# A change to a kernel

A Trainium2 kernel in raw Bass. Each change is traced through the code before it is run; then its result is given, and at the end why.

## The inputs

From the reference program:

~~~python
kernel_name = 'mk_decoder_preln_d4_seqx_r8_8ab293'
~~~

The reference program's inputs, by name, type and shape:

~~~text
x: float32 [2, 512, 128]
ctx_768: float32 [2, 32, 96]
L0_attn_Wq: float32 [128, 128]
L0_attn_Wk: float32 [128, 128]
L0_attn_Wv: float32 [128, 128]
L0_attn_Wo: float32 [128, 128]
L0_attn_q_scale: float32 [16]
L0_attn_k_scale: float32 [16]
L0_xattn_Wq: float32 [128, 128]
L0_xattn_bq: float32 [128]
L0_xattn_Wk: float32 [96, 128]
L0_xattn_bk: float32 [128]
L0_xattn_Wv: float32 [96, 128]
L0_xattn_bv: float32 [128]
L0_xattn_Wo: float32 [128, 128]
L0_xattn_bo: float32 [128]
L0_ffn_W_router: float32 [128, 4]
L0_ffn_W1: float32 [4, 128, 512]
L0_ffn_b1: float32 [4, 512]
L0_ffn_Wo: float32 [512, 128]
L0_ffn_bo: float32 [128]
L0_ffn_ln_gamma: float32 [128]
L0_ffn_ln_beta: float32 [128]
L1_attn_Wq: float32 [128, 128]
L1_attn_bq: float32 [128]
L1_attn_Wk: float32 [128, 128]
L1_attn_bk: float32 [128]
L1_attn_Wv: float32 [128, 128]
L1_attn_bv: float32 [128]
L1_attn_Wo: float32 [128, 128]
L1_attn_norm_w: float32 [8]
L1_xattn_Wq: float32 [128, 512]
L1_xattn_Wk: float32 [96, 512]
L1_xattn_Wv: float32 [96, 512]
L1_xattn_Wo: float32 [512, 128]
L1_xattn_bo: float32 [128]
L1_ffn_router_w: float32 [128, 9]
L1_ffn_router_b: float32 [9]
L1_ffn_w1: float32 [8, 128, 512]
L1_ffn_w2: float32 [8, 512, 128]
L2_attn_mask: bool [256, 256]
L2_attn_Wq: float32 [128, 128]
L2_attn_Wk: float32 [128, 128]
L2_attn_Wv: float32 [128, 128]
L2_attn_Wout: float32 [128, 128]
L2_xattn_Wq: float32 [128, 128]
L2_xattn_Wk: float32 [128, 96]
L2_xattn_Wv: float32 [128, 96]
L2_xattn_Wo: float32 [128, 128]
L2_xattn_bo: float32 [128]
L2_ffn_w_gate: float32 [512, 128]
L2_ffn_w_up: float32 [512, 128]
L2_ffn_w_down: float32 [128, 512]
L3_attn_qw: float32 [128, 128]
L3_attn_kw: float32 [128, 128]
L3_attn_vw: float32 [128, 128]
L3_attn_ow: float32 [128, 128]
L3_xattn_Wq: float32 [128, 128]
L3_xattn_bq: float32 [128]
L3_xattn_Wk: float32 [96, 128]
L3_xattn_bk: float32 [128]
L3_xattn_Wv: float32 [96, 128]
L3_xattn_bv: float32 [128]
L3_xattn_Wo: float32 [128, 128]
L3_xattn_bo: float32 [128]
L3_ffn_router_w: float32 [16, 128]
L3_ffn_router_bias: float32 [16]
L3_ffn_bank_mag: float32 [16, 128, 256]
L3_ffn_bank_freq: float32 [16, 128, 256]
L3_ffn_bank_phase: float32 [16, 256]
L3_ffn_bank_down: float32 [16, 256, 128]
L3_ffn_norm_w: float32 [128]
~~~

## The kernel

This version passes the check below. Parts that the changes do not touch are left out, as marked.

~~~python
import concourse.bass as bass
from concourse import mybir
from contextlib import ExitStack
F32 = mybir.dt.float32
BF16 = mybir.dt.bfloat16
ACT = mybir.ActivationFunctionType
ALU = mybir.AluOpType
AXIS = mybir.AxisListType
P = 128
BATCH, SEQ, D = 2, 512, 128
TILES = BATCH * SEQ // P
TPB = SEQ // P
BANK = 512
LN_EPS = 1e-5
HEADS, DH = 16, 8
GH = 4
HG = HEADS // GH
GROUPS = BATCH * HG
SLOTS = 2 * GH
PARTS = 6
SHIFT = PARTS * DH
STACK = 64
NEG = -1e30
KEYS, CTX_D = 32, 96
MAGIC = 12582912.0
BIG_INDEX = 1000.0
def spread(ap, axis, n):
    ap = ap.unsqueeze(axis)
    shape = list(ap.shape)
    shape[axis] = n
    return ap.to_broadcast(shape)
class Signal:
    def __init__(self, handle):
        self.handle, self.base = handle, 0
    def at(self, n):
        return n + self.base
    def close(self, total):
        self.base += total
class Chain:
    def __init__(self, engine, signal):
        self.engine, self.paced, self.count = engine, signal, 0
# ... lines 42 to 44 left out
    def finish(self):
        self.engine.wait_ge(self.paced.handle, self.paced.at(self.count))
# ... lines 47 to 49 left out
class Core:
# ... lines 51 to 57 stand in the diff
        self.stats = self.sbuf("bn_stats", [P, TILES, 6], F32)
# ... lines 59 to 61 left out
        self.minus_half = self.sbuf("minus_half", [P, 1], F32)
        self.ones = self.sbuf("ones", [P, P], F32)
        self.psum = ctx.enter_context(nc.psum_tensor("psum", [P, 8, BANK], F32))
        self.bank = [self.psum[:, i, :] for i in range(8)]
    def sbuf(self, name, shape, dt):
        return self.ctx.enter_context(self.nc.sbuf_tensor(name, shape, dt))
    def sig(self, name):
        if name not in self.signals:
            self.signals[name] = Signal(self.ctx.enter_context(self.nc.semaphore(name)))
        return self.signals[name]
def norm_vector(core, dve):
# ... lines 73 to 75 left out
    for half in range(BATCH):
# ... lines 77 to 86 left out
    for half in range(BATCH):
        dve.wait_ge(rstd.handle, rstd.at(half + 1))
        for t in range(half * TPB, (half + 1) * TPB):
            dve.tensor_scalar(core.xn[:, t, :], x[:, t, :], mv[:, t, 0:1], core.rstd[:, t:t + 1],
                              ALU.subtract, ALU.mult).then_inc(xn.handle, 1)
def norm_gpsimd(core, pool):
    var_eps, rstd = core.sig("ln_var_eps"), core.sig("ln_rstd")
    for half in range(BATCH):
        part = slice(half * TPB, (half + 1) * TPB)
# ... lines 96 to 104 stand in the diff
        if t % TPB == TPB - 1:
            last.then_inc(xnT_ps.handle, 1)
def norm_scalar(core, act):
    xnT_ps, xnT = core.sig("ln_xnT_ps"), core.sig("ln_xnT")
    for half in range(BATCH):
        act.wait_ge(xnT_ps.handle, xnT_ps.at(half + 1))
        act.copy(core.xnT[:, half * SEQ:(half + 1) * SEQ], core.bank[half][:, :]).then_inc(xnT.handle, 1)
def norm_close(core):
    for name, total in (("ln_stats", TILES), ("ln_aggr", TILES), ("ln_var_eps", BATCH), ("ln_rstd", BATCH),
                        ("ln_xn", TILES), ("ln_xnT_ps", BATCH), ("ln_xnT", BATCH)):
# ... lines 115 to 117 left out
        self.name, self.kind, self.causal, self.scale = name, kind, causal, scale
# ... lines 119 to 121 left out
def self_attention_project(core, cfg, w, w_sem, qk, v):
    nc = core.nc
    sig = core.sig
    proj, evac, norm_in, norm_out = sig("sa_proj"), sig("sa_evac"), sig("sa_norm_in"), sig("sa_norm_out")
    chain = sig("dve_chain")
    xnT, squared, tabled = sig("ln_xnT"), sig("sa_squared"), sig("sa_tabled")
# ... lines 128 to 131 left out
        norm2 = sbuf("norm2", [P, GROUPS * TPB, SLOTS])
        norm1 = sbuf("norm1", [P, GROUPS * TPB, SLOTS])
# ... lines 134 to 161 left out
        def sum_squares(dve, link, b):
            if cfg.kind == "silu":
                link(dve.tensor_tensor(squares[:, of(b)], rows[:, of(b)], rows[:, of(b)], ALU.mult))
            else:
                dve.wait_ge(squared.handle, squared.at(b + 1))
            link(dve.tensor_reduce(factor[:, of(b), :], squares[:, of(b)], AXIS.X, ALU.add))
            if cfg.kind == "silu":
                last = dve.tensor_scalar(norm2[:, of(b), :], factor[:, of(b), :], 1e-34, None, ALU.max)
            else:
                last = dve.tensor_scalar(norm2[:, of(b), :], factor[:, of(b), :], 1.0 / DH, 2.0 ** -23,
                                         ALU.mult, ALU.add)
            last.then_inc(norm_in.handle, 1)
# ... lines 174 to 265 left out
    if cfg.kind in ("silu", "square"):
# ... lines 267 to 272 left out
def square_heads(core, cfg, qk, v, attn):
    nc, sig = core.nc, core.sig
    softmax = cfg.kind != "square"
    stack_k, stack_q, k_ps, q_ps = sig("sa_stack_k"), sig("sa_stack_q"), sig("sa_turned"), sig("sa_turned_first")
# ... lines 277 to 279 left out
    exp_done, masked, pv_done = sig("weights_exp"), sig("sa_masked"), sig("sa_pv")
# ... lines 281 to 285 left out
    U = 2 * TPB
# ... lines 287 to 294 left out
        stack = [sbuf(f"stack{i}", [P, TPB, SLOTS, STACK], BF16) for i in range(2)]
        parts = sbuf("parts", [P, 3, TPB, SLOTS, DH], BF16)
        rest = sbuf("rest", [P, TPB, SLOTS, DH])
# ... lines 298 to 300 left out
        kT = sbuf("kT", [P, 3, 2, 2, SEQ], BF16)
        qT = sbuf("qT", [P, 3, 2, SEQ], BF16)
# ... lines 303 to 340 left out
        def stack_keys(dve, p, parts, done):
            h, m, lo = parts[:, 0], parts[:, 1], parts[:, 2]
            for i, part in enumerate((h, h, h, m, m, lo)):
                dve.tensor_copy(stack[p][:, :, GH:SLOTS, i * DH:(i + 1) * DH], part[:, :, GH:SLOTS, :])\
                   .then_inc(done.handle, 1)
        def stack_queries(engine, p, parts, done):
            h, m, lo = parts[:, 0], parts[:, 1], parts[:, 2]
            if softmax:
                engine.memset(stack[p][:, :, 0:GH, SHIFT:SHIFT + 3], 0.0).then_inc(done.handle, 1)
            for i, part in enumerate((h, m, lo, h, m, h)):
                engine.tensor_copy(stack[p][:, :, 0:GH, i * DH:(i + 1) * DH], part[:, :, 0:GH, :])\
                      .then_inc(done.handle, 1)
        def take_v(pool, g, p):
            if not (isinstance(g, int) and g < 2):
                wait_alone(pool, pv_done, (g - 1) * TPB)
            pool.tensor_copy(v_now[p][:, :, :, 0:DH],
                             v[:, bass.ds(g, 1), :, :].rearrange("p o t (h d) -> p (o t) h d", d=DH))\
                .then_inc(v_ready.handle, 1)
        def make_stack(pool, g, p):
            steps = [(g - 1) * CHAINED]
            def link(instruction):
                instruction.then_inc(pool_chain.handle, 1)
                steps[0] += 1
                wait_alone(pool, pool_chain, steps[0])
# ... lines 365 to 399 left out
        def scores(pe, g, i, first=False):
# ... lines 401 to 495 left out
        def copy_keys(act, g):
            act.wait_ge(k_ps.handle, k_ps.at(g + 1))
            for half in range(2):
                rows = slice(half * STACK, (half + 1) * STACK)
                act.copy(kT[rows, bass.ds(g % 3, 1), half, :, :].rearrange("p o a s -> p (o a) s"),
                         transposed(7)[rows, :, :]).then_inc(k_ready.handle, 1)
        def copy_queries(act, g):
            act.wait_ge(q_ps.handle, q_ps.at(g + 1))
            act.copy(qT[:, bass.ds(g % 3, 1), :, :].rearrange("p o a s -> p (o a) s"), transposed(7))\
               .then_inc(q_ready.handle, 1)
# ... lines 506 to 666 left out
    for s, total in ((stack_k, LAST * PARTS), (stack_q, LAST * Q_READY), (first_k, PARTS), (first_q, Q_READY),
                     (k_ps, GROUPS), (q_ps, GROUPS),
                     (k_ready, 2 * GROUPS), (q_ready, GROUPS), (st_done, GROUPS * U), (exp_done, GROUPS * U),
                     (pv_done, GROUPS * TPB), (o_copied, GROUPS), (o_ps, GROUPS), (o_done, GROUPS),
                     (v_ready, GROUPS), (filled, 8), (zeroed, 6), (pool_chain, LAST * CHAINED)):
        s.close(total)
    if softmax:
        for s, total in ((s_done, GROUPS * S), (max_done, GROUPS * S), (shift, GROUPS), (q2_ps, GROUPS),
                         (q2_ready, GROUPS), (inv_done, GROUPS)):
            s.close(total)
# ... lines 677 to 689 stand in the diff
    laid_out = [sig(f"streamed{i}") for i in range(3)]
    ring_full, max_done, shift = sig("sa_ring"), sig("sa_max"), sig("sa_shift")
    q2_ready, st_done, stack_q = sig("sa_q2"), sig("scores_ps"), sig("sa_stack_q")
    exp_done, masked, pv_done = sig("weights_exp"), sig("sa_masked"), sig("sa_pv")
# ... lines 694 to 697 left out
    U = 2 * TPB
    S = 12 if cfg.causal else 16
# ... lines 700 to 706 stand in the diff
    SLOW = cfg.kind != "plain"
    E = GH
    stacks = nc.dram_tensor(f"{cfg.name}_stacks", (GROUPS // 2, 2, PARTS, 2, P // 4, SEQ), BF16).ap()
    PLACES = (((0, 3, 1), (3, 2, 1), (5, 1, 1)), ((1, 3, 2), (2, 2, 2), (0, 1, 1)))
    with ExitStack() as ctx:
        def sbuf(name, shape, dt=F32):
            return ctx.enter_context(nc.sbuf_tensor(f"{cfg.name}_{name}", shape, dt))
        scratch = sbuf("scratch", [P, TPB * 2 * P]) if SLOW else None
        norm2, norm1, factor = [sbuf(name, [P, TILES * 2 * HEADS]) if cfg.kind == "silu" else None
# ... lines 716 to 718 left out
        stack = [sbuf(f"stack{i}", [P, TPB, 2, 2, 2, STACK], BF16) for i in range(2)]
        key_stack = sbuf("key_stack", [P, TPB, 2, 2, 2, STACK], BF16)
        key_rest = [sbuf(f"key_rest{i}", [P, TPB, GH, DH]) for i in range(2)]
        rest = [sbuf(f"rest{i}", [P, TPB, GH, DH]) for i in range(2)]
        v_now = [sbuf(f"v_now{i}", [P, TPB, GH, 32]) for i in range(2)]
        kT, qT = core.kT, core.qT
# ... lines 725 to 730 left out
        def score_steps():
            steps = []
            for qt in range(TPB):
                width = (qt + 1) * P if cfg.causal else SEQ
# ... lines 735 to 737 left out
        def steps_at(g, u):
            if u <= 3:
                first, last = [AHEAD + n * (S - AHEAD) // 3 for n in (u - 1, u)]
                return [(g + 1, i) for i in range(first, last)] if g + 1 <= LAST else []
            first, last = [n * AHEAD // (U - 3) for n in (u - 4, u - 3)]
            return [(g + 2, i) for i in range(first, last)] if g + 2 <= LAST else []
        def ring_order():
            order = [("scores", 0, i) for i in range(S)] + [("k", 1, 0), ("q", 1, 0)]
            order += [("scores", 1, i) for i in range(BEFORE_Q2)] + [("q2", 0, 0)]
            order += [("scores", 1, i) for i in range(BEFORE_Q2, AHEAD)]
# ... lines 748 to 755 stand in the diff
                        order.append(("q2", g + 1, 0))
            return order + [("out", LAST, 0)]
        order = ring_order()
        place = {item: n for n, item in enumerate(order)}
        def ring_bank(item):
            return core.bank[RING[place[item] % 3]]
        def wait_emptied(pe, item):
            if place[item] < 3:
                return
            kind, g, i = order[place[item] - 3]
# ... lines 766 to 788 left out
        def two_bytes(bank):
            return bank[:, :].bitcast(BF16).rearrange("p (a s) -> p a s", a=2)
# ... lines 791 to 807 left out
        def few_of(b):
            return slice(b * TPB * 2 * HEADS, (b + 1) * TPB * 2 * HEADS)
# ... lines 810 to 812 left out
        def sum_squares(dve, link, b):
            dve.wait_ge(evac.handle, evac.at(2 * TPB * (b + 1)))
            squares = by_channel(scratch[:, :])
            total = factor[:, few_of(b)].rearrange("p (x e) -> p x e", e=E)
            link(dve.tensor_tensor(scratch[:, :], flat[:, of(b)], flat[:, of(b)], ALU.mult))
            for half in (DH // 2, DH // 4):
                link(dve.tensor_tensor(squares[:, :, 0:half, :], squares[:, :, 0:half, :],
                                       squares[:, :, half:2 * half, :], ALU.add))
            link(dve.tensor_tensor(total, squares[:, :, 0, :], squares[:, :, 1, :], ALU.add))
            dve.tensor_scalar(norm2[:, few_of(b)], factor[:, few_of(b)], 1e-34, None, ALU.max)\
               .then_inc(norm_in.handle, 1)
# ... lines 824 to 838 left out
        def rotate(dve, link, b, n):
            def pairs(a):
# ... lines 841 to 857 left out
        def finish_heads(dve, link, b, n):
            if cfg.kind == "silu":
                scale_heads(dve, link, b, n)
            elif cfg.kind == "rope":
# ... lines 862 to 892 stand in the diff
            high, mid, low = [stack[g // 2 % 2][:, :, g % 2, :, :, SHIFT + i].rearrange("p t a h -> p t (a h)")
                              for i in range(3)]
            link(pool.tensor_scalar(top, top, -1.0, None, ALU.mult))
            link(pool.tensor_copy(high, top))
            link(pool.tensor_tensor(left, top, high, ALU.subtract))
            link(pool.tensor_copy(mid, left))
            pool.tensor_tensor(low, left, mid, ALU.subtract).then_inc(shift.handle, 1)
        def take_v(pool, g):
            pool.wait_ge(evac.handle, evac.at(2 * TPB * (g // HG + 1)))
            if g >= 2:
                pool.wait_ge(pv_done.handle, pv_done.at((g - 1) * TPB))
            pool.tensor_copy(v_now[g % 2][:, :, :, 0:DH], v[:, g, :, :].rearrange("p t (h d) -> p t h d", d=DH))\
                .then_inc(v_ready.handle, 1)
# ... lines 906 to 911 left out
        def pool_group(pool, link, g):
            for u in range(1, U + 1):
# ... lines 914 to 917 left out
                if cfg.causal and u == U and g < LAST:
                    mask_weights(pool, g + 1, 0)
                if u == 2 and g < LAST:
# ... lines 921 to 931 stand in the diff
                          start=True, stop=True).then_inc(proj.handle, 1)
        def turn(pe, p):
            wait_ready(pe, p // 2)
            if p == 1:
                pe.wait_ge(evac.handle, evac.at(2 * (TPB + 1)))
            else:
                wait_emptied(pe, ("turn", p, 0))
            for t in range(TPB):
                last = pe.transpose(turned_bank(p)[:, t * P:(t + 1) * P], qk[:, p, t, :], core.ident)
            last.then_inc(turned.handle if p == 1 else ring_full.handle, 1)
        def transpose_stacks(pe, out, a, g, done):
# ... lines 943 to 945 left out
            last.then_inc(done.handle, 1)
        def first_T(pe):
# ... lines 948 to 961 stand in the diff
        def scores(pe, g, i):
            item = ("scores", g, i)
# ... lines 964 to 970 stand in the diff
                    pe.wait_ge(laid_out[g // 2 % 3].handle, laid_out[g // 2 % 3].at(LAYOUTS * 16))
            wait_emptied(pe, item)
            half = heads[0] % 2
            tile = dict(tile_position=(half * STACK, 0))
# ... lines 975 to 1020 left out
        def tensor_group(pe, g):
            for u in range(1, U + 1):
                if u < U:
                    scores_T(pe, g, u)
                elif g < LAST:
# ... lines 1026 to 1033 stand in the diff
                    output_T(pe, g - 1)
                if u == 6 and g < LAST:
# ... lines 1036 to 1038 left out
        def weights(act, g, u):
            kt, pair = divmod(u, 2)
            act.wait_ge(st_done.handle, st_done.at(g * U + u + 1))
# ... lines 1042 to 1045 left out
            act.activation(probs[(g * TPB + kt) % 3][:, 2 * pair:2 * pair + 2, q_from:SEQ],
                           core.psum[:, b0:b0 + 2, 0:SEQ - q_from], ACT.Exp, scale=cfg.scale)\
               .then_inc(exp_done.handle, 1)
        def evacuate(act):
            func = ACT.Silu if cfg.kind == "silu" else ACT.Copy
            for t in range(TILES):
                b, tb = divmod(t, TPB)
                act.wait_ge(proj.handle, proj.at(t + 1))
                ps = core.bank[2 + t % 4]
                act.activation(qk[:, 2 * b:2 * b + 2, tb, :], ps[:, 0:256].rearrange("p (a c) -> p a c", a=2), func)\
# ... lines 1056 to 1065 stand in the diff
            else:
                wait_filled(act, ("turn", p, 0))
            if p == 3:
                act.wait_ge(parts_out.handle, parts_out.at(16 * 6))
            act.copy(split[:, p % 2, 0, :], turned_bank(p)[:, :]).then_inc(high_done.handle, 1)
# ... lines 1071 to 1080 stand in the diff
        def copy_output(act, g):
            act.wait_ge(pv_done.handle, pv_done.at((g + 1) * TPB))
            act.copy(oT[:, :], core.bank[6][:, :]).then_inc(o_copied.handle, 1)
        def scalar_group(act, g):
            for u in range(1, U):
# ... lines 1086 to 1095 stand in the diff
                weights(act, g + 1, 0)
        def take_rest(dve, p):
            if p > 1:
                wait_filled(dve, ("turn", p, 0))
            dve.wait_ge(high_done.handle, high_done.at(p))
            dve.tensor_tensor(remains[p % 2][:, :], turned_bank(p)[:, :], split[:, p % 2, 0, :], ALU.subtract)\
               .then_inc(rest_done.handle, 1)
        def take_low(dve, p):
            dve.wait_ge(mid_done.handle, mid_done.at(p))
            dve.tensor_tensor(split[:, p % 2, 2, :], remains[p % 2][:, :], split[:, p % 2, 1, :], ALU.subtract)\
               .then_inc(low_done.handle, 1)
# ... lines 1107 to 1110 left out
        def maxima(dve, g, i):
            item = ("scores", g, i)
            qt, heads, width = score_steps()[i]
# ... lines 1114 to 1127 left out
        def vector_group(dve, link, g):
# ... lines 1129 to 1140 stand in the diff
            @block.sync
            def _(sp):
                for p in range(1, GROUPS // 2):
                    for n, made in enumerate((high_done, mid_done, low_done)):
                        sp.wait_ge(made.handle, made.at(p))
                        store_part(sp, p, n)
                    sp.wait_ge(parts_out.handle, parts_out.at(16 * 6 * p))
                    if p == 3:
                        sp.wait_ge(st_done.handle, st_done.at(2 * U))
                    lay_out(sp, p)
            @block.gpsimd
            def _(pool):
# ... lines 1153 to 1163 stand in the diff
                    pool.memset(a, value).then_inc(filled.handle, 1)
                for p in range(2):
                    pool.memset(v_now[p][:, :, :, DH:32], 0.0).then_inc(filled.handle, 1)
# ... lines 1167 to 1175 stand in the diff
                    mask_weights(pool, 0, 0)
                for g in range(GROUPS):
                    pool_group(pool, link, g)
# ... lines 1179 to 1186 stand in the diff
                    scores(pe, 0, i)
                second_T(pe)
                for i in range(BEFORE_Q2):
# ... lines 1190 to 1198 left out
            @block.scalar
# ... lines 1200 to 1208 stand in the diff
                for g in range(GROUPS):
# ... lines 1210 to 1212 left out
            def _(dve):
                norm_vector(core, dve)
# ... lines 1215 to 1228 stand in the diff
                        take_low(dve, 1)
# ... lines 1230 to 1232 left out
                for g in range(GROUPS):
                    vector_group(dve, link, g)
# ... lines 1235 to 1251 stand in the diff
        s.close(total)
    if cfg.causal:
        masked.close(GROUPS * U)
def self_attention_out(core, cfg, w, attn):
    nc, sig = core.nc, core.sig
    ps, attnT_ready, done, added = sig("out_turned"), sig("xa_o"), sig("out_ps"), sig("out_added")
    with nc.sbuf_tensor(f"{cfg.name}_attnT", [P, TILES * P], F32) as attnT, nc.Block() as block:
# ... lines 1259 to 1293 left out
def self_attention(core, cfg, w, w_sem):
    with core.nc.sbuf_tensor(f"{cfg.name}_qk", [P, GROUPS // cfg.side, TPB, cfg.side * SLOTS * DH], F32) as qk, \
            core.nc.sbuf_tensor(f"{cfg.name}_v", [P, GROUPS, TPB, GH * DH], F32) as v, \
            core.nc.sbuf_tensor(f"{cfg.name}_attn", [P, TILES * HG, GH * DH], F32) as attn:
# ... lines 1298 to 1311 left out
        at, self.cols = 0, {}
        for part, width in (("wq", self.inner), ("wo", self.inner), ("bo", D), ("bq", self.chunks),
                            ("bk", self.chunks), ("bv", self.inner)):
# ... lines 1315 to 1324 left out
def prepare_context(core, cfgs, w, w_sem, ctx_w, ctx_sem):
    nc, sig = core.nc, core.sig
# ... lines 1327 to 1329 left out
    at = BATCH * KEYS + BATCH * P
    wk, wv = {}, {}
    for cfg in cfgs:
# ... lines 1333 to 1336 left out
    for cfg in cfgs:
# ... lines 1338 to 1343 left out
    with nc.sbuf_tensor("cx_k_rows", [P, len(cfgs), 4, BATCH * KEYS], F32) as k_rows, \
            nc.sbuf_tensor("cx_v_rows", [P, len(cfgs), BATCH, BANK], F32) as v_rows, nc.Block() as block:
# ... lines 1346 to 1361 left out
        def _(act):
            act.wait_ge(v_done.handle, v_done.at(len(cfgs)))
            for n, cfg in enumerate(cfgs):
                for b in range(BATCH):
                    act.copy(v_rows[:, n, b, 0:cfg.inner], v_ps[cfg.name, b]).then_inc(v_copied.handle, 1)
        def mask_values(engine, n, b):
# ... lines 1368 to 1371 left out
            return engine.tensor_tensor(core.vbd[cfg.name][:, b, :, :], rows, mask, ALU.mult)
        def add_value_bias(engine, n, b):
            rows = v_rows[:, n, b, 0:cfgs[n].inner]
# ... lines 1375 to 1380 stand in the diff
                    if cfgs[n].biased:
                        pool.wait_ge(w_sem[cfgs[n].name], 16)
                        add_value_bias(pool, n, b).then_inc(v_biased.handle, 1)
                        pool.wait_ge(v_biased.handle, v_biased.at(biased.index(n) * BATCH + b + 1))
                    mask_values(pool, n, b).then_inc(v_made.handle, 1)
# ... lines 1386 to 1391 stand in the diff
                dve.wait_ge(w_sem[cfg.name], 16)
                for c in range(cfg.chunks):
                    src = k_ps[cfg.name][:, c * BATCH * KEYS:(c + 1) * BATCH * KEYS]
# ... lines 1395 to 1420 left out
    for s, total in ((v_copied, len(cfgs) * BATCH), (v_biased, len(biased) * BATCH), (v_made, len(on_gpsimd) * BATCH)):
        s.close(total)
    chain.close(count[0])
def cross_attention(core, cfg, w, w_sem):
    nc, sig = core.nc, core.sig
    H, C, PK = cfg.heads, cfg.chunks, cfg.prob_chunks
# ... lines 1427 to 1429 left out
    exp_done, inv_done, prob, pT_ps, pT_ready = (sig("weights_exp"), sig("weights_inv"), sig("xa_prob"), sig("xa_pT_ps"),
                                                 sig("xa_pT"))
    o_ps, o_ready, out_ps, out_read, chain = (sig("out_turned"), sig("xa_o"), sig("out_ps"), sig("out_added"),
                                              sig("dve_chain"))
    nan_in, nan_ps, replaced, xnT = sig("xa_nan_in"), sig("xa_nan_ps"), sig("xa_replaced"), sig("ln_xnT")
    kbd, vbd, cols = core.kbd[cfg.name], core.vbd[cfg.name], cfg.cols
    WIDTH = H * KEYS
# ... lines 1437 to 1441 left out
        qT = sbuf("qT", [P, C, TILES * P])
# ... lines 1443 to 1495 left out
        def project(pe, t):
            pe.wait_ge(o_ready.handle, o_ready.at(t + 1))
            if t >= 2:
                pe.wait_ge(out_read.handle, out_read.at(t - 1))
            for c in range(C):
                last = pe.matmul(core.bank[4 + t % 2][:, 0:D], oT[:, c, t * P:(t + 1) * P],
                                 w[:, cols["wo"]][:, c * D:(c + 1) * D], start=c == 0, stop=c == C - 1)
            last.then_inc(out_ps.handle, 1)
# ... lines 1504 to 1638 left out
    for s, total in ((q_ps, BATCH * C), (q_ready, BATCH * C), (s_ps, TILES), (minus_max, TILES), (inv_done, TILES), (top_done, TILES), (x_biased, 1),
                     (exp_done, TILES), (prob, TILES), (pT_ps, TILES), (pT_ready, TILES),
                     (o_ps, TILES), (o_ready, TILES), (out_ps, TILES), (out_read, TILES), (chain, count[0])):
        s.close(total)
    if cfg.guarded:
        for s, total in ((clip_done, TILES), (nan_in, 1), (nan_ps, 1), (replaced, BATCH)):
# ... lines 1645 to 1653 left out
def router_tensor(core, pe, router, n, done, bank=2):
    xnT = core.sig("ln_xnT")
# ... lines 1656 to 1665 left out
    nc, sig = core.nc, core.sig
# ... lines 1667 to 1790 left out
    for s, total in ((logits_ps, 1), (picked, 1), (masked, E), (mT_ps, E * BATCH), (mT_ready, E * BATCH),
                     (oT_ps, BATCH), (oT_ready, BATCH), (h_ps, C * BATCH), (h_ready, C * BATCH), (y_ps, BATCH),
                     (var_eps, 1), (rstd, 1), (chain, count[0])):
# ... lines 1794 to 1797 left out
    nc, sig = core.nc, core.sig
# ... lines 1799 to 1810 left out
        rest = sbuf("rest", [P, TILES, N])
# ... lines 1812 to 1816 left out
        def load(sp, e, p, later=False):
# ... lines 1818 to 1825 left out
        def up(pe, e, p, half_e, first=False):
# ... lines 1827 to 1834 left out
        def down(pe, e, p, half_e, first=False):
# ... lines 1836 to 1925 left out
    for s, total in ((logits_ps, 1), (exp_in, 1), (exp_out, 1), (w1_in[0], 16 * E // 2), (w1_in[1], 16 * E // 2),
                     (w2_in[0], 16 * E // 2), (w2_in[1], 16 * E // 2), (up_ps, E * C), (h_ready, E * C),
                     (y_ps, E * BATCH), (y_read, E * BATCH), (chain, count[0])):
# ... lines 1929 to 1932 left out
    nc, sig = core.nc, core.sig
# ... lines 1934 to 2087 left out
    for s, total in ((sums_in, 1), (x_gate_ready, 1), (sums_ps, 1), (wq_ready, 3), (xq_ready, TILES), (xT_ps, BATCH), (xT_ready, BATCH),
                     (gu_ps, TILES), (gate_ready, TILES), (gu_read, TILES), (hq_ready, TILES), (hT_ps, TILES),
                     (hT_ready, TILES), (y_ps, TILES), (scaled, TILES), (chain, count[0])):
# ... lines 2091 to 2099 left out
def routed_experts(core, w, w_sem, up_dram, down_dram, out):
    nc, sig = core.nc, core.sig
# ... lines 2102 to 2117 left out
    exp_done, ln_done, z_done, u_done, k_done, block_known = sig("ff_exp"), sig("ff_ln"), sig("ff_z"), sig("ff_u"), sig("ff_k"), sig("ff_block_known")
# ... lines 2119 to 2150 left out
        before = sbuf("before", [P, N])
# ... lines 2152 to 2162 left out
        second = sbuf("second", [P, B])
# ... lines 2164 to 2556 left out
                count[0] = link.count
# ... lines 2558 to 2570 stand in the diff
        layout, n_consts = constants_layout()
        const = core.sbuf("constants", [P, n_consts], F32)
        core.const = {name: const[:, cols] for name, cols in layout.items()}
        core.ident, core.keep_k = core.const["ident"], core.const["keep_k"]
        core.rope_cos, core.rope_sin = core.const["rope_cos"], core.const["rope_sin"]
        core.rope_half_cos, core.rope_half_sin = core.const["rope_half_cos"], core.const["rope_half_sin"]
        core.ident_bf_t = core.sbuf("ident_bf", [P, P], BF16)
        core.mask_q_t = core.sbuf("mask_q_bf", [P, P], BF16)
        core.mask_k_t = core.sbuf("mask_k_bf", [P, P], BF16)
        core.mask_halves = core.sbuf("mask_halves_bf", [P, 2, P], BF16)
        core.ident_halves = core.sbuf("ident_halves_bf", [P, STACK], BF16)
# ... lines 2582 to 2587 stand in the diff
            w_sem[name] = ctx.enter_context(nc.semaphore(f"loaded_{name}"))
        core.kbd, core.vbd = {}, {}
        for cfg in CROSS:
            core.kbd[cfg.name] = core.sbuf(f"{cfg.name}_kbd", [P, BATCH, cfg.chunks, cfg.heads_per_chunk * KEYS], F32)
            core.vbd[cfg.name] = core.sbuf(f"{cfg.name}_vbd", [P, BATCH, max(cfg.chunks, cfg.prob_chunks), P], F32)
# ... lines 2593 to 2611 stand in the diff
                dve.tensor_copy(core.ident_halves[:, :], core.const["ident_halves"]).then_inc(made, 1)
# ... lines 2613 to 2619 stand in the diff
            def _(sp):
                for name in packs:
# ... lines 2622 to 2649 left out
    layout, n = constants_layout()
# ... lines 2651 to 2710 left out
    packs = {}
# ... lines 2712 to 2721 left out
    ctx = get("ctx_768")
# ... lines 2723 to 2726 left out
    for cfg in CROSS:
        prefix, turned = by_layer[cfg.name]
        wq, wk, wv, wo = [get(prefix + n).T if turned else get(prefix + n) for n in ("Wq", "Wk", "Wv", "Wo")]
        packs["context"] += [wk, wv]
        packs[cfg.name] = [wq, wo.reshape(cfg.chunks, P, D).transpose(1, 0, 2).reshape(P, -1), rows(get(prefix + "bo"))]
# ... lines 2732 to 2771 left out
~~~

## The check

Each version is built for the chip and then run in the instruction-level simulator with its race detector on. The run must end, and the outputs must be finite and agree with the reference within bounds. A version can fail by a data race, a semaphore race, a deadlock, NaN or inf, wrong values, a read of memory that it has not written, or a refusal by the build. The simulator fills memory that was never written with NaN and refuses most reads of bytes that still belong to an earlier tile. The race detector takes semaphore waits and drains, with what follows from them, as order. Queue order serves between TensorE's matmuls and transposes, except in the row-tile case below; on another engine it does not order a compute instruction's write after an earlier compute instruction's read, whatever the distance. It also counts as data races, when nothing orders them, two engines on one PSUM bank and 32-partition quadrant, reads included; two matmuls from different row tiles of one tiling mode into one bank and quadrant; and two Pool instructions in which different Q7 cores both read or both write the same 16 partitions, the cores being counted from each operand's start partition. A wait on an engine's compute instruction covers its earlier compute instructions. Most reads of SBUF or PSUM bytes last written under another tensor's name are refused, padding included.

## Change 1, to the kernel above

~~~diff
--- before.py
+++ after.py
@@ -51,7 +51,6 @@
     def __init__(self, nc, ctx):
         self.nc, self.ctx = nc, ctx
         self.signals = {}
-        self.tails_filled = False
         self.x = self.sbuf("x_resid", [P, TILES, D], F32)
         self.xn = self.sbuf("x_normed", [P, TILES, D], F32)
         self.xnT = self.sbuf("x_normed_T", [P, TILES * P], F32)
@@ -96,9 +95,9 @@
         pool.wait_ge(var_eps.handle, var_eps.at(half + 1))
         pool.tensor_tensor(core.rstd[:, part], core.var_eps[:, part],
                            core.minus_half[:, 0:1].to_broadcast([P, TPB]), ALU.pow).then_inc(rstd.handle, 1)
-def norm_tensor(core, pe):
+def norm_tensor(core, pe, *halves):
     xn, xnT_ps = core.sig("ln_xn"), core.sig("ln_xnT_ps")
-    for t in range(TILES):
+    for t in [b * TPB + n for b in halves or range(BATCH) for n in range(TPB)]:
         pe.wait_ge(xn.handle, xn.at(t + 1))
         last = pe.transpose(core.bank[t // TPB][:, (t % TPB) * P:(t % TPB + 1) * P],
                             core.xn[:, t, :], core.ident)
@@ -677,13 +676,12 @@
     else:
         masked.close(GROUPS * U)
     dve_chain.close(CHAINED + (GROUPS * SHIFT_CHAINED if softmax else 0))
-TWO_ONES = 1.0019378662109375
 def softmax_attention(core, cfg, w, w_sem, qk, v, attn):
     nc, sig = core.nc, core.sig
     proj, evac, norm_in, norm_out = sig("sa_proj"), sig("sa_evac"), sig("sa_norm_in"), sig("sa_norm_out")
     xnT, ready, dve_chain = sig("ln_xnT"), sig("sa_ready"), sig("dve_chain")
-    stack_k, first_ps, first_copied, second_copied = (sig("sa_stack_k"), sig("sa_turned_first"), sig("sa_first"),
-                                                      sig("sa_second"))
+    stack_k, first_ps, second_copied = sig("sa_stack_k"), sig("sa_turned_first"), sig("sa_second")
+    first_copied = [sig("sa_first"), sig("sa_rooted")]
     turned, high_done, rest_done = sig("sa_turned"), sig("sa_high"), sig("sa_rest")
     mid_done, low_done = sig("sa_mid"), sig("sa_low")
     parts_out = sig("sa_parts_out")
@@ -700,7 +698,8 @@
     LAST = GROUPS - 1
     AHEAD = 8 if cfg.causal else 10
     RING = (0, 1, 7)
-    BEFORE_Q2, TURN_AT = 3, {1: 2, 4: 3}
+    BEFORE_Q2, TURN_AT = 3, {(0, 6): 2, (1, 3): 3}
+    FINISH_AT = (1, 3, 5)
     STACKED, LAYOUTS = 3, 4
     FILLS = 7
     LATER = GROUPS // 2 - 1
@@ -748,8 +747,8 @@
             for g in range(GROUPS):
                 for u in range(1, U + 1):
                     order += [("scores", *step) for step in steps_at(g, u)]
-                    if g == 1 and u in TURN_AT:
-                        order.append(("turn", TURN_AT[u], 0))
+                    if (g, u) in TURN_AT:
+                        order.append(("turn", TURN_AT[g, u], 0))
                     if u == 5 and g > 0:
                         order.append(("out", g - 1, 0))
                     if u == 6 and g < LAST:
@@ -862,31 +861,35 @@
                 rotate(dve, link, b, n)
         def stack_parts(engine, link, src, to, left, high, mid, low, done):
             def places(at):
-                return to[:, :, at[1]:at[-1] + 1:max(1, at[-1] - at[1]) if len(at) == 3 else 1, :]
+                return to[:, :, :, at[1]:at[-1] + 1:max(1, at[-1] - at[1]) if len(at) == 3 else 1, :]
             def thrice(at):
-                return spread(to[:, :, at[0], :], 2, len(at) - 1)
-            first, second = to[:, :, high[0], :], to[:, :, mid[0], :]
-            link(engine.tensor_copy(first.rearrange("p (t a) d -> p t a d", t=TPB), src))
+                return spread(to[:, :, :, at[0], :], 3, len(at) - 1)
+            first, second = to[:, :, :, high[0], :], to[:, :, :, mid[0], :]
+            link(engine.tensor_copy(first, src))
             engine.tensor_copy(places(high), thrice(high)).then_inc(done.handle, 1)
-            link(engine.tensor_tensor(left, src, first.rearrange("p (t a) d -> p t a d", t=TPB), ALU.subtract))
-            link(engine.tensor_copy(second.rearrange("p (t a) d -> p t a d", t=TPB), left))
+            link(engine.tensor_tensor(left, src, first, ALU.subtract))
+            link(engine.tensor_copy(second, left))
             engine.tensor_copy(places(mid), thrice(mid)).then_inc(done.handle, 1)
-            engine.tensor_tensor(to[:, :, low, :].rearrange("p (t a) d -> p t a d", t=TPB), left,
-                                 second.rearrange("p (t a) d -> p t a d", t=TPB), ALU.subtract).then_inc(done.handle, 1)
-        def channels(p, kq, half):
+            engine.tensor_tensor(to[:, :, :, low, :], left, second, ALU.subtract).then_inc(done.handle, 1)
+        def pairs_of(g):
+            return slice(g * GH // 2, (g + 1) * GH // 2)
+        def queries_stacked(g):
+            return 2 * STACKED * (g + 1 if g < 2 else g // 2 + 2)
+        def channels(p, kq, half, pairs):
             at = kq * STACK + half * 32
-            return qk[:, p, :, at:at + 32].rearrange("p t (d e) -> p t e d", d=DH)
-        def stack_of(a, half):
-            return a[:, :, :, :, half, 0:PARTS * DH].rearrange("p t g a (i d) -> p (t g a) i d", d=DH)
-        def stack_queries(pool, link, p, half):
+            return qk[:, p, :, at:at + 32].rearrange("p t (d e) -> p t e d", d=DH)[:, :, pairs, :]
+        def stack_of(a, half, pairs):
+            every = a.rearrange("p t g a h c -> p t (g a) h c")
+            return every[:, :, pairs, half, 0:PARTS * DH].rearrange("p t e (i d) -> p t e i d", d=DH)
+        def stack_queries(pool, link, p, half, pairs=slice(0, GH)):
             if p >= 2 and half == 0:
                 wait_filled(pool, ("q2", 2 * p - 3, 0))
             wait_ready(pool, p // 2)
-            stack_parts(pool, link, channels(p, 0, half), stack_of(stack[p % 2], half), rest[half][:, :, :, :],
-                        (1, 3, 5), (2, 4), 0, stack_q)
-        def stack_keys(dve, link, half):
-            stack_parts(dve, link, channels(0, 1, half), stack_of(key_stack, half), key_rest[half][:, :, :, :],
-                        (0, 1, 2), (3, 4), 5, stack_k)
+            stack_parts(pool, link, channels(p, 0, half, pairs), stack_of(stack[p % 2], half, pairs),
+                        rest[half][:, :, pairs, :], (1, 3, 5), (2, 4), 0, stack_q)
+        def stack_keys(dve, link, half, pairs):
+            stack_parts(dve, link, channels(0, 1, half, pairs), stack_of(key_stack, half, pairs),
+                        key_rest[half][:, :, pairs, :], (0, 1, 2), (3, 4), 5, stack_k)
         def make_shift(pool, link, g):
             pool.wait_ge(max_done.handle, max_done.at((g + 1) * S))
             top, left = maxes[g % 2][:, :, :], shift_rest[:, :, :]
@@ -921,11 +924,10 @@
                     take_v(pool, g + 1)
                 if u == 6 and (g + 3) // 2 < GROUPS // 2:
                     stack_queries(pool, link, (g + 3) // 2, (g + 1) % 2)
-        def project(pe):
+        def project(pe, b):
             pe.wait_ge(w_sem, 16)
-            for t in range(TILES):
-                if t % TPB == 0:
-                    pe.wait_ge(xnT.handle, xnT.at(t // TPB + 1))
+            pe.wait_ge(xnT.handle, xnT.at(b + 1))
+            for t in range(b * TPB, (b + 1) * TPB):
                 if t >= 4:
                     pe.wait_ge(evac.handle, evac.at(2 * (t - 3)))
                 pe.matmul(core.bank[2 + t % 4][:, 0:384], core.xnT[:, t * P:(t + 1) * P], w[:, W_QKV],
@@ -948,14 +950,16 @@
             pe.wait_ge(filled.handle, filled.at(5))
             pe.wait_ge(stack_k.handle, stack_k.at(2 * STACKED))
             transpose_stacks(pe, two_bytes(core.bank[6]), key_stack, 0, first_ps)
-            pe.wait_ge(stack_q.handle, stack_q.at(2 * STACKED))
+            pe.wait_ge(stack_q.handle, stack_q.at(queries_stacked(0)))
             transpose_stacks(pe, two_bytes(core.bank[7]), stack[0], 0, first_ps)
         def second_T(pe):
+            pe.wait_ge(stack_k.handle, stack_k.at(4 * STACKED))
+            pe.wait_ge(stack_q.handle, stack_q.at(queries_stacked(1)))
             for item, a in ((("k", 1, 0), key_stack), (("q", 1, 0), stack[0])):
                 wait_emptied(pe, item)
                 transpose_stacks(pe, two_bytes(ring_bank(item)), a, 1, ring_full)
         def shifted_T(pe, g):
-            pe.wait_ge(stack_q.handle, stack_q.at(2 * STACKED * (g // 2 + 1)))
+            pe.wait_ge(stack_q.handle, stack_q.at(queries_stacked(g)))
             pe.wait_ge(shift.handle, shift.at(g + 1))
             wait_emptied(pe, ("q2", g, 0))
             transpose_stacks(pe, two_bytes(ring_bank(("q2", g, 0))), stack[g // 2 % 2], g, ring_full)
@@ -964,7 +968,8 @@
             qt, heads, width = score_steps()[i]
             if i == 0:
                 if g == 0:
-                    pe.wait_ge(first_copied.handle, first_copied.at(2))
+                    for copied in first_copied:
+                        pe.wait_ge(copied.handle, copied.at(1))
                 elif g == 1:
                     pe.wait_ge(second_copied.handle, second_copied.at(2))
                 else:
@@ -1026,8 +1031,8 @@
                     scores_T(pe, g + 1, 0)
                 for step in steps_at(g, u):
                     scores(pe, *step)
-                if g == 1 and u in TURN_AT:
-                    turn(pe, TURN_AT[u])
+                if (g, u) in TURN_AT:
+                    turn(pe, TURN_AT[g, u])
                 if u == 1 and g > 0:
                     values(pe, g - 1, TPB - 1)
                 if u == 5 and g > 0:
@@ -1056,10 +1061,9 @@
                    .then_inc(evac.handle, 1)
                 act.activation(v[:, b * HG:(b + 1) * HG, tb, :], ps[:, 256:384].rearrange("p (g c) -> p g c", g=HG),
                                func).then_inc(evac.handle, 1)
-            if cfg.kind == "silu":
-                for b in range(BATCH):
-                    act.wait_ge(norm_in.handle, norm_in.at(b + 1))
-                    act.activation(norm1[:, few_of(b)], norm2[:, few_of(b)], ACT.Sqrt).then_inc(norm_out.handle, 1)
+        def take_root(act, b):
+            act.wait_ge(norm_in.handle, norm_in.at(b + 1))
+            act.activation(norm1[:, few_of(b)], norm2[:, few_of(b)], ACT.Sqrt).then_inc(norm_out.handle, 1)
         def take_high(act, p):
             if p == 1:
                 act.wait_ge(turned.handle, turned.at(1))
@@ -1071,10 +1075,12 @@
         def take_mid(act, p):
             act.wait_ge(rest_done.handle, rest_done.at(p))
             act.copy(split[:, p % 2, 1, :], remains[p % 2][:, :]).then_inc(mid_done.handle, 1)
-        def copy_first(act):
-            for n, to in enumerate((kT, qT)):
-                act.wait_ge(first_ps.handle, first_ps.at(n + 1))
-                act.copy(to[:, 0, 0, :, :], two_bytes(core.bank[6 + n])).then_inc(first_copied.handle, 1)
+        def copy_keys(act):
+            act.wait_ge(first_ps.handle, first_ps.at(1))
+            act.copy(kT[:, 0, 0, :, :], two_bytes(core.bank[6])).then_inc(first_copied[0].handle, 1)
+        def copy_queries(dve):
+            dve.wait_ge(first_ps.handle, first_ps.at(2))
+            dve.tensor_copy(qT[:, 0, 0, :, :], two_bytes(core.bank[7])).then_inc(first_copied[1].handle, 1)
         def copy_shifted(act, g):
             wait_filled(act, ("q2", g, 0))
             act.copy(q2T[g % 2][:, :, :], two_bytes(ring_bank(("q2", g, 0)))).then_inc(q2_ready.handle, 1)
@@ -1086,10 +1092,10 @@
                 weights(act, g, u)
                 if u == 1 and g > 0:
                     copy_output(act, g - 1)
-                if g == 1 and u in TURN_AT:
-                    take_high(act, TURN_AT[u])
-                if g == 1 and u - 1 in TURN_AT:
-                    take_mid(act, TURN_AT[u - 1])
+                if (g, u) in TURN_AT:
+                    take_high(act, TURN_AT[g, u])
+                if (g, u - 1) in TURN_AT:
+                    take_mid(act, TURN_AT[g, u - 1])
                 if u == 6 and g < LAST:
                     copy_shifted(act, g + 1)
             if g < LAST:
@@ -1129,12 +1135,12 @@
             for u in range(1, U + 1):
                 for step in steps_at(g, u):
                     maxima(dve, *step)
-                if g == 0 and u in (2, 4, 6):
-                    finish_heads(dve, link, 1, u // 2 - 1)
-                if g == 1 and u in TURN_AT:
-                    take_rest(dve, TURN_AT[u])
-                if g == 1 and u - 2 in TURN_AT:
-                    take_low(dve, TURN_AT[u - 2])
+                if g == 0 and u in FINISH_AT:
+                    finish_heads(dve, link, 1, FINISH_AT.index(u))
+                if (g, u) in TURN_AT:
+                    take_rest(dve, TURN_AT[g, u])
+                if (g, u - 2) in TURN_AT:
+                    take_low(dve, TURN_AT[g, u - 2])
                 if u == 5 and g > 0:
                     finish(dve, g - 1)
         with nc.Block() as block:
@@ -1153,11 +1159,6 @@
                 norm_gpsimd(core, pool)
                 link = Chain(pool, pool_chain)
                 pool.wait_ge(norm_done.handle, norm_done.at(BATCH))
-                if not core.tails_filled:
-                    for half in range(2):
-                        at = slice(half * STACK + STACK // 2, (half + 1) * STACK)
-                        for a, value in ((qT, 0.0), (kT, TWO_ONES)):
-                            link(pool.memset(a[at, 1:3, :, :, :].rearrange("p n g a s -> p (n g a s)").bitcast(F32), value))
                 tails = [a[:, :, :, :, :, SHIFT:STACK].rearrange("p t g a h c -> p (t g a h) c")
                          for a in (*stack, key_stack)]
                 for a, value in zip(tails, (0.0, 0.0, 1.0)):
@@ -1167,9 +1168,11 @@
                 pool.wait_ge(filled.handle, filled.at(5))
                 for p in range(2):
                     pool.memset(v_now[p][:, :, :, DH:DH + 1], 1.0).then_inc(filled.handle, 1)
-                for half in range(2):
-                    stack_queries(pool, link, 0, half)
-                take_v(pool, 0)
+                for g in range(2):
+                    for half in range(2):
+                        stack_queries(pool, link, 0, half, pairs_of(g))
+                    if g == 0:
+                        take_v(pool, 0)
                 stack_queries(pool, link, 1, 0)
                 make_shift(pool, link, 0)
                 if cfg.causal:
@@ -1179,8 +1182,9 @@
                 counts["pool"] = link.count
             @block.tensor
             def _(pe):
-                norm_tensor(core, pe)
-                project(pe)
+                for b in range(BATCH):
+                    norm_tensor(core, pe, b)
+                    project(pe, b)
                 turn(pe, 1)
                 first_T(pe)
                 for i in range(S):
@@ -1200,9 +1204,13 @@
             def _(act):
                 norm_scalar(core, act)
                 evacuate(act)
+                if cfg.kind == "silu":
+                    take_root(act, 0)
                 take_high(act, 1)
-                copy_first(act)
+                copy_keys(act)
                 take_mid(act, 1)
+                if cfg.kind == "silu":
+                    take_root(act, 1)
                 act.preload_act_table_set("exp_and_others")
                 copy_shifted(act, 0)
                 weights(act, 0, 0)
@@ -1215,14 +1223,17 @@
                 link = Chain(dve, dve_chain)
                 if cfg.kind == "silu":
                     dve.wait_ge(w_sem, 16)
-                    for b in range(BATCH):
-                        sum_squares(dve, link, b)
+                    sum_squares(dve, link, 0)
                 for n in range(3):
                     finish_heads(dve, link, 0, n)
                 wait_ready(dve, 0)
-                for half in range(2):
-                    stack_keys(dve, link, half)
+                for g in range(2):
+                    for half in range(2):
+                        stack_keys(dve, link, half, pairs_of(g))
                 take_rest(dve, 1)
+                if cfg.kind == "silu":
+                    sum_squares(dve, link, 1)
+                copy_queries(dve)
                 for i in range(S):
                     maxima(dve, 0, i)
                     if i == 2:
@@ -1235,17 +1246,16 @@
                 finish(dve, LAST)
                 counts["dve"] = link.count
     norm_close(core)
-    core.tails_filled = True
     if SLOW:
         ready.close(BATCH)
     if cfg.kind == "silu":
         norm_in.close(BATCH)
         norm_out.close(BATCH)
-    for s, total in ((proj, TILES), (evac, 2 * TILES), (stack_k, 2 * STACKED), (first_ps, 2), (first_copied, 2),
+    for s, total in ((proj, TILES), (evac, 2 * TILES), (stack_k, 4 * STACKED), (first_ps, 2), *[(copied, 1) for copied in first_copied],
                      (second_copied, 2), (turned, 1), (high_done, LATER), (rest_done, LATER),
                      (mid_done, LATER), (low_done, LATER), (ring_full, len(order)),
                      (max_done, GROUPS * S), (shift, GROUPS), (q2_ready, GROUPS), (st_done, GROUPS * U),
-                     (stack_q, STACKED * GROUPS), (exp_done, GROUPS * U), (pv_done, GROUPS * TPB),
+                     (stack_q, STACKED * (GROUPS + 2)), (exp_done, GROUPS * U), (pv_done, GROUPS * TPB),
                      (o_copied, GROUPS), (o_done, GROUPS), (inv_done, GROUPS), (v_ready, GROUPS),
                      (filled, FILLS), (pool_chain, counts["pool"]), (dve_chain, counts["dve"]),
                      (parts_out, 16 * 6 * LATER), *[(one, LAYOUTS * 16) for one in laid_out]):
@@ -1375,6 +1385,7 @@
             return engine.tensor_tensor(rows, rows, w[cfgs[n].name][:, cfgs[n].cols["bv"]], ALU.add)
         @block.gpsimd
         def _(pool):
+            pool.wait_ge(core.consts_loaded, 16)
             for n in on_gpsimd:
                 for b in range(BATCH):
                     pool.wait_ge(v_copied.handle, v_copied.at(n * BATCH + b + 1))
@@ -1386,6 +1397,7 @@
         @block.vector
         def _(dve):
             link = Chain(dve, chain)
+            dve.wait_ge(core.consts_loaded, 16)
             dve.wait_ge(k_done.handle, k_done.at(len(cfgs)))
             for n, cfg in enumerate(cfgs):
                 pack, cols = w[cfg.name], cfg.cols
@@ -2558,13 +2570,15 @@
     norm_close(core)
 def constants_layout():
     at, layout = 0, {}
-    for name, width in (("ident", P), ("mask_q", P), ("mask_k", P), ("keep_k", P), ("iota", 16),
+    for name, width in (("ident", P), ("mask_halves", 2 * P), ("ident_halves", STACK), ("mask_q", P), ("mask_k", P),
+                        ("keep_k", P), ("iota", 16),
                         ("rope_cos", 512), ("rope_sin", 512), ("rope_half_cos", 256), ("rope_half_sin", 256),
                         ("head_mask8", 16), ("row_mask8", 512), ("head_mask64", 8), ("row_mask64", 512),
-                        ("head_mask32", 4), ("row_mask32", 128), ("mask_halves", 2 * P), ("ident_halves", STACK)):
+                        ("head_mask32", 4), ("row_mask32", 128)):
         layout[name] = slice(at, at + width)
         at += width
     return layout, at
+TWO_ONES = 1.0019378662109375
 def decoder(nc, x_in, consts, packs, streamed, out):
     with ExitStack() as ctx:
         core = Core(nc, ctx)
@@ -2582,6 +2596,7 @@
         core.ident_bf, core.mask_q, core.mask_k = core.ident_bf_t[:, :], core.mask_q_t[:, :], core.mask_k_t[:, :]
         loaded = ctx.enter_context(nc.semaphore("inputs_loaded"))
         made = ctx.enter_context(nc.semaphore("constants_made"))
+        core.consts_loaded = ctx.enter_context(nc.semaphore("consts_loaded"))
         w, w_sem = {}, {}
         for name, ap in packs.items():
             w[name] = core.sbuf(f"w_{name}", [ap.shape[0], ap.shape[1]], F32)
@@ -2593,19 +2608,33 @@
         core.turned = ctx.enter_context(ExitStack())
         core.kT = core.turned.enter_context(nc.sbuf_tensor("heads_kT", [P, 3, 2, 2, SEQ], BF16))
         core.qT = core.turned.enter_context(nc.sbuf_tensor("heads_qT", [P, 3, 2, 2, SEQ], BF16))
+        pool_filled = core.sig("sa_filled").handle
+        core.sig("sa_filled").close(2)
+        def fill_tails(engine, turned, value, done):
+            for half in range(2):
+                at = slice(half * STACK + STACK // 2, (half + 1) * STACK)
+                two = turned[at, 1:3, :, :, :].rearrange("p n g a s -> p (n g a s)").bitcast(F32)
+                engine.memset(two, value).then_inc(done, 1)
         with nc.Block() as block:
             @block.sync
             def _(sp):
                 sp.dma_start(core.x[:, :, :], x_in.rearrange("b (t p) d -> p (b t) d", p=P)).then_inc(loaded, 16)
-                sp.dma_start(const[:, :], consts).then_inc(loaded, 16)
-                for name, ap in packs.items():
+                first = layout["keep_k"].start
+                sp.dma_start(const[:, 0:first], consts[:, 0:first]).then_inc(loaded, 16)
+                for n, (name, ap) in enumerate(packs.items()):
+                    if n == 1:
+                        sp.dma_start(const[:, first:], consts[:, first:]).then_inc(core.consts_loaded, 16)
                     sp.dma_start(w[name][:, :], ap).then_inc(w_sem[name], 16)
             @block.gpsimd
             def _(pool):
                 pool.memset(core.minus_half[:, :], -0.5).then_inc(made, 1)
                 pool.memset(core.ones[:, :], 1.0).then_inc(made, 1)
+                pool.wait_ge(made, 2)
+                fill_tails(pool, core.qT, 0.0, pool_filled)
+                pool.wait_ge(pool_filled, 2)
             @block.vector
             def _(dve):
+                fill_tails(dve, core.kT, TWO_ONES, made)
                 dve.wait_ge(loaded, 32)
                 dve.tensor_copy(core.mask_halves[:, :, :].rearrange("p a c -> p (a c)"), core.const["mask_halves"])\
                    .then_inc(made, 1)
@@ -2613,7 +2642,7 @@
                 dve.tensor_copy(core.ident_bf, core.ident).then_inc(made, 1)
                 dve.tensor_copy(core.mask_q, core.const["mask_q"]).then_inc(made, 1)
                 dve.tensor_copy(core.mask_k, core.const["mask_k"]).then_inc(made, 1)
-                dve.wait_ge(made, 7)
+                dve.wait_ge(made, 9)
         run_layers(core, w, w_sem, streamed, out)
         with nc.Block() as block:
             @block.sync
~~~

### Trace

1. Hunks, in order.
- Core drops `tails_filled`.
- `norm_tensor` gains `*halves` (banks 0 and 1, `ln_xn`, `ln_xnT_ps`).
- `TWO_ONES` moves to just above `decoder`.
- `first_copied` becomes two semaphores, `sa_first` and `sa_rooted`.
- `TURN_AT` is keyed by (g, u), and `FINISH_AT` is (1, 3, 5).
- `stack_parts`, `channels` and `stack_of` keep t and e apart, and `channels` and `stack_of` take a slice of pairs. `queries_stacked` gives the counts.
- `project(pe, b)` works per batch, on banks 2 to 5.
- `second_T`, `shifted_T` and `scores` get new waits.
- `take_root` is split from `evacuate`. `copy_first` becomes `copy_keys` (ScalarE, bank 6) and `copy_queries` (VectorE, bank 7).
- The tail memsets leave the softmax block. Two waits on `consts_loaded` enter `prepare_context`.
- The constants are reordered and loaded by two DMAs. `fill_tails` runs in the setup block on `made` and `sa_filled`, and the last wait goes from 7 to 9.

2. PE order. For b=0: transposes to bank 0, `xnT.at(1)`, then tiles 0..3 into banks 2..5. For b=1: transposes to bank 1, `xnT.at(2)`, then tile 4 waits evac 2, tile 5 waits 4, tile 7 waits 8. ScalarE does `norm_scalar` for both halves and then `evacuate`. The second half's copy needs only the bank 1 transposes, which come after matmuls 0..3, and these do not wait on evac. No cycle arises.

3. Stack counts. Each `stack_parts` call increments `done` three times. Queries: g=0 has two halves, 6; g=1 gives 12; p=1 gives 18, p=2 gives 24, p=3 gives 30. `queries_stacked` returns 6, 12, 18, 18, 24, 24, 30, 30 for g=0..7, and the close is 3*(8+2)=30. Keys: 4 calls give 12, which is `4 * STACKED`. First, `stack_k.at(6)` covers g=0, and `second_T` waits for 12. All agree.

4. Do the operands remain legal? `pairs_of(1)` is 2:4, the two a-slots of g=1. `tensor_tensor` operands such as `left` are t, e, d: three free dims, the limit of the three-pattern form that the Trainium skill's page on DVE scalar operands names. The copies `places(high)` from `thrice(high)` have t, e, i, d: t steps 512 and e steps 128 with count 2, so these do not fold, and four free dims remain. The SBUF page speaks of a 4-D tensor layout for an operand, and such a copy has one source and no second pattern. Nothing printed makes it illegal.

5. First copies. VectorE reaches `copy_queries` after `take_rest(dve, 1)` and, for silu, `sum_squares(1)`. `take_rest` needs `high_done` 1, from ScalarE `take_high`, which follows `take_root(0)`, fed by `sum_squares(0)`. `sum_squares(1)` waits evac 16, which `evacuate` completes before all of that. ScalarE `take_root(1)` waits norm_in 2, after VectorE's sum, and nothing VectorE does before it needs ScalarE past `take_mid`. No deadlock. `scores(0, 0)` waits for both semaphores, each at 1, and each closes with 1.

6. Turns: (0,6) makes p=2 and (1,3) makes p=3. ScalarE takes mid at u+1 and VectorE takes low at u+2, giving (0,7), (0,8), (1,4), (1,5); all exist, since U=8 and `scalar_group` runs u=1..7. `ring_order` uses the same keys. For p=3, `take_high` still waits `parts_out` 96. Head finishing at u=1, 3, 5 precedes turn 2 at u=6. Closed by the `FINISH_AT` lines, apart from the ready waits left out.

7. Constants. The first DMA covers ident, mask_halves, ident_halves, mask_q and mask_k, all that the setup block reads, and `loaded` reaches 32 by both full increments. keep_k, iota, the rope tables and the head masks arrive with `consts_loaded`. Only `prepare_context` waits for it. Whether a rope or keep_k reader precedes that call depends on `run_layers`, whose lines are left out; this stays open and the verdict does not rest on it.

8. Setup block on `sa_filled`: Pool increments it twice and waits for 2, and `close(2)` shifts the base, so later `filled.at(5)` means 7. One producer, no ambiguity. The tail rows of slots 1 and 2 are partitions 32..63 and 96..127; both names, heads_qT and heads_kT, are those read later.

9. Setup block on `made`. Who can raise it before `pool.wait_ge(made, 2)` passes? Pool: `memset(core.minus_half...)` +1 and `memset(core.ones...)` +1. VectorE: `fill_tails(dve, core.kT, TWO_ONES, made)` +1 and +1, issued before `dve.wait_ge(loaded, 32)`, hence with no wait of any sort in front. So four increments from two engines are unordered, and the wait asks for 2. It can be met by Pool's two, by VectorE's two, or by one of each.

10. Does something order VectorE's pair after Pool's wait? VectorE has no wait before them, and Pool signals nothing to VectorE except `made` itself, waited at 9 at the end. The old code had a single wait at 7 that needed all seven increments (2 + 5), so it was unambiguous. Now the total is 2+2+5=9, right for the last wait, but the intermediate threshold is not.

11. What rests on the wait? Pool writes minus_half and ones on partitions 0..127 with eight cores. The next memset starts at partition 32, so with cores counted from the start partition, core 0 writes what core 2 wrote. That is the pair the wait should separate; the GPSIMD page says consecutive Pool instructions are no barrier between cores. If VectorE's increments meet the wait, that ordering is absent too. By length, VectorE's memset of 2048 words per half is far slower than Pool's short ones, so values would hold in a plain run; the ambiguity exists nonetheless.

12. Weighing. Counts, ring and copies close. Open is the late constants load, out of sight. The setup block runs first, and its `made >= 2` wait can be satisfied by different increments on every layer mix, independent of the cfg. The forecast is a semaphore race in the first block; a data race there, or on late constants, ranks behind it.

Verdict before the run: it fails with a semaphore race (chance of passing: 13 in 100).

### Result

The version failed with a semaphore race.

~~~text
SemaphoreRace: Pool (I-74) waits for semaphore $101 constants_made >= 2, which can be met by Pool (I-71) (incremented it to 1), Pool (I-72) (incremented it to 2) and also by DVE (I-79) (incremented it to 3), DVE (I-80) (incremented it to 4): on hardware the wait may pass after either.
~~~

## Trying a fix

Steps 9 to 11 of the trace found this fault: `pool.wait_ge(made, 2)` on `constants_made` (semaphore $101) can be met by Pool I-71 and I-72 or by DVE I-79 and I-80. The repair tried here counts only Pool's memsets, because VectorE's two tail fills and five constant copies also raise `made`.

~~~diff
--- before.py
+++ after.py
@@ -2610,5 +2610,5 @@
         core.qT = core.turned.enter_context(nc.sbuf_tensor("heads_qT", [P, 3, 2, 2, SEQ], BF16))
         pool_filled = core.sig("sa_filled").handle
-        core.sig("sa_filled").close(2)
+        core.sig("sa_filled").close(4)
         def fill_tails(engine, turned, value, done):
             for half in range(2):
@@ -2628,9 +2628,9 @@
             @block.gpsimd
             def _(pool):
-                pool.memset(core.minus_half[:, :], -0.5).then_inc(made, 1)
-                pool.memset(core.ones[:, :], 1.0).then_inc(made, 1)
-                pool.wait_ge(made, 2)
+                pool.memset(core.minus_half[:, :], -0.5).then_inc(pool_filled, 1)
+                pool.memset(core.ones[:, :], 1.0).then_inc(pool_filled, 1)
+                pool.wait_ge(pool_filled, 2)
                 fill_tails(pool, core.qT, 0.0, pool_filled)
-                pool.wait_ge(pool_filled, 2)
+                pool.wait_ge(pool_filled, 4)
             @block.vector
             def _(dve):
@@ -2643,5 +2643,5 @@
                 dve.tensor_copy(core.mask_q, core.const["mask_q"]).then_inc(made, 1)
                 dve.tensor_copy(core.mask_k, core.const["mask_k"]).then_inc(made, 1)
-                dve.wait_ge(made, 9)
+                dve.wait_ge(made, 7)
         run_layers(core, w, w_sem, streamed, out)
         with nc.Block() as block:
~~~

`sa_filled` now has Pool as its only producer here: two increments, a wait for 2, two more, a wait for 4, and `close(4)` moves the base to match. `made` keeps two tail fills and five copies, all from VectorE, so 7 is its full total. The counts look firm. The main risk was hidden by the first fault: a left-out layer may read `keep_k` or the rope tables before any wait on `consts_loaded`. Chance of passing: 76 in 100.

The patched version passed the check.

The run confirms that the ambiguous wait is gone and that no other fault shows in the check; the patched version was not run on a chip. The patch cures the fault and adds no order between the engines: VectorE's fills of `core.kT` still start without a wait for Pool. It gives up nothing of the change. Another mend, a wait in VectorE for Pool's two increments before its fills, would cost that overlap.

## Why change 1 failed

For a wait for at least a count that its engine does not yet know to be reached, with increments of equal size as here, an increment that it did not count is safe only when it is ordered after the wait or after the increments that were counted. The check's semaphore race detection applies this rule; VectorE's fills met neither condition. Before the change, both engines raised `made` too, but its only wait, `dve.wait_ge(made, 7)`, needed all 2 + 5 increments.

Chip harm is unclear, not run. An early pass drops the order between the full-partition memsets and the `core.qT` memsets starting at partition 32, where different Q7 cores write the same 16 partitions, a real trn2 hazard. The tensors are distinct, however, and VectorE would have to contribute an increment before both short Pool memsets finish.

The trace in hindsight. The forecast was right. Steps 9 and 10 decided it, and they hold. Recounted: query counts 6, 12, 18, 18, 24, 24, 30, 30; key total 12; evac waits 2, 4, 6 and 8 for tiles 4 to 7, and 16 for the second sum; 2048 fp32 words per VectorE memset; 2 + 2 + 5 = 9. Step 7 left the late constants open because the body of `run_layers` is not printed. The patched version keeps that split load, so the check finds no fault there; it likewise accepts the four-dim copies of step 4. The Pool overlap of step 11 stays separated in the patched version by `pool.wait_ge(pool_filled, 2)`.

To carry over. When a change adds an intermediate wait on a semaphore that several engines increment, list every increment that could arrive before it; with increments of equal size, a threshold below the total that the waiting engine does not yet know to be reached is ambiguous unless the others are ordered after the wait or after the increments that the wait counts.
